# Rescheduling the transposes of the first batch's rows across the last attention unit and the start of the FFN phase

A Trainium2 kernel in raw Bass, reviewed for correctness before it was run.

## The reference

~~~python
import numpy as np
import jax
import jax.numpy as jnp
def _softmax(x, axis=-1):
    return jax.nn.softmax(x, axis=axis)
def _gelu(x):
    return jax.nn.gelu(x, approximate=True)
def _silu(x):
    return jax.nn.silu(x)
def _sigmoid(x):
    return jax.nn.sigmoid(x)
def _layernorm(x, axis=-1, eps=1e-05):
    m = jnp.mean(x, axis=axis, keepdims=True)
    v = jnp.var(x, axis=axis, keepdims=True)
    return (x - m) / jnp.sqrt(v + eps)
def _scatter_add(tgt, idx, src, axis=0):
    return tgt.at[idx].add(src)
def _segment_sum(src, seg, n):
    return jax.ops.segment_sum(src, seg, n)
kernel_name = 'mk_sandwich_d1_jaxref_r8_91a45b'
def setup_inputs(seed: int=0):
    np.random.seed(seed)
    _w = jnp.asarray
    def _L0_attn_setup():
        import jax, jax.numpy as jnp
        import numpy as np
        HIDDEN = 512
        NH = 32
        NKV = 8
        HD = 128
        GS = 128
        BASE = 10000.0
        B, S = (2, 256)
        def _dequant(codes, scales):
            w = codes.astype(jnp.float32) - 8.0
            return w * jnp.repeat(scales, GS, axis=0)
        def _rope(x):
            s, d = (x.shape[2], x.shape[3])
            pos = jnp.arange(s, dtype=jnp.float32)
            inv_freq = 1.0 / BASE ** (jnp.arange(0, d, 2, dtype=jnp.float32) / d)
            f = pos[:, None] * inv_freq[None, :]
            cos = jnp.cos(f)[None, None]
            sin = jnp.sin(f)[None, None]
            xe = x[..., ::2]
            xo = x[..., 1::2]
            re = xe * cos - xo * sin
            ro = xo * cos + xe * sin
            return jnp.stack([re, ro], axis=-1).reshape(x.shape)
        key = jax.random.key(seed)
        ks = jax.random.split(key, 9)
        def codes(k, i, o):
            return jax.random.randint(k, (i, o), 0, 16, dtype=jnp.int32)
        def scales(k, i, o):
            return jax.random.uniform(k, (i // GS, o), dtype=jnp.float32) * 0.02
        return {'hidden_states': jax.random.normal(ks[0], (B, S, HIDDEN), jnp.float32), 'q_codes': codes(ks[1], HIDDEN, NH * HD), 'q_scales': scales(ks[2], HIDDEN, NH * HD), 'k_codes': codes(ks[3], HIDDEN, NKV * HD), 'k_scales': scales(ks[4], HIDDEN, NKV * HD), 'v_codes': codes(ks[5], HIDDEN, NKV * HD), 'v_scales': scales(ks[6], HIDDEN, NKV * HD), 'o_codes': codes(ks[7], NH * HD, HIDDEN), 'o_scales': scales(ks[8], NH * HD, HIDDEN)}
    _L0_attn_in = _L0_attn_setup()
    def _L0_ffn_setup():
        import jax, jax.numpy as jnp
        import numpy as np
        D_MODEL = 512
        D_FF = 1376
        def _dequant_linear(x, w_int, scale):
            return jnp.einsum('bsd,fd->bsf', x, w_int.astype(x.dtype)) * scale
        key = jax.random.key(seed)
        ks = jax.random.split(key, 7)
        x = jax.random.normal(ks[0], (2, 256, D_MODEL), dtype=jnp.float32)
        gate_w = jax.random.randint(ks[1], (D_FF, D_MODEL), -127, 127, dtype=jnp.int32)
        up_w = jax.random.randint(ks[2], (D_FF, D_MODEL), -127, 127, dtype=jnp.int32)
        down_w = jax.random.randint(ks[3], (D_MODEL, D_FF), -127, 127, dtype=jnp.int32)
        gate_s = jax.random.uniform(ks[4], (D_FF,), dtype=jnp.float32) * 0.01 + 0.001
        up_s = jax.random.uniform(ks[5], (D_FF,), dtype=jnp.float32) * 0.01 + 0.001
        down_s = jax.random.uniform(ks[6], (D_MODEL,), dtype=jnp.float32) * 0.01 + 0.001
        return {'x': x, 'gate_w': gate_w, 'gate_s': gate_s, 'up_w': up_w, 'up_s': up_s, 'down_w': down_w, 'down_s': down_s}
    _L0_ffn_in = _L0_ffn_setup()
    _d = {'L0_attn_hidden_states': _L0_attn_in['hidden_states'], 'L0_attn_q_codes': _L0_attn_in['q_codes'], 'L0_attn_q_scales': _L0_attn_in['q_scales'], 'L0_attn_k_codes': _L0_attn_in['k_codes'], 'L0_attn_k_scales': _L0_attn_in['k_scales'], 'L0_attn_v_codes': _L0_attn_in['v_codes'], 'L0_attn_v_scales': _L0_attn_in['v_scales'], 'L0_attn_o_codes': _L0_attn_in['o_codes'], 'L0_attn_o_scales': _L0_attn_in['o_scales'], 'L0_ffn_gate_w': _L0_ffn_in['gate_w'], 'L0_ffn_gate_s': _L0_ffn_in['gate_s'], 'L0_ffn_up_w': _L0_ffn_in['up_w'], 'L0_ffn_up_s': _L0_ffn_in['up_s'], 'L0_ffn_down_w': _L0_ffn_in['down_w'], 'L0_ffn_down_s': _L0_ffn_in['down_s']}
    _x0 = _d['L0_attn_hidden_states']
    _d['L0_attn_hidden_states'] = jax.random.normal(jax.random.fold_in(jax.random.key(seed), 1), (4, 512, 512), dtype=_x0.dtype)
    del _x0
    return _d
def reference(L0_attn_hidden_states, L0_attn_q_codes, L0_attn_q_scales, L0_attn_k_codes, L0_attn_k_scales, L0_attn_v_codes, L0_attn_v_scales, L0_attn_o_codes, L0_attn_o_scales, L0_ffn_gate_w, L0_ffn_gate_s, L0_ffn_up_w, L0_ffn_up_s, L0_ffn_down_w, L0_ffn_down_s):
    def _L0_attn_ref(hidden_states, q_codes, q_scales, k_codes, k_scales, v_codes, v_scales, o_codes, o_scales):
        import jax, jax.numpy as jnp
        import numpy as np
        HIDDEN = 512
        NH = 32
        NKV = 8
        HD = 128
        GS = 128
        BASE = 10000.0
        B, S = (2, 256)
        def _dequant(codes, scales):
            w = codes.astype(jnp.float32) - 8.0
            return w * jnp.repeat(scales, GS, axis=0)
        def _rope(x):
            s, d = (x.shape[2], x.shape[3])
            pos = jnp.arange(s, dtype=jnp.float32)
            inv_freq = 1.0 / BASE ** (jnp.arange(0, d, 2, dtype=jnp.float32) / d)
            f = pos[:, None] * inv_freq[None, :]
            cos = jnp.cos(f)[None, None]
            sin = jnp.sin(f)[None, None]
            xe = x[..., ::2]
            xo = x[..., 1::2]
            re = xe * cos - xo * sin
            ro = xo * cos + xe * sin
            return jnp.stack([re, ro], axis=-1).reshape(x.shape)
        b, s, _ = hidden_states.shape
        q = hidden_states @ _dequant(q_codes, q_scales)
        k = hidden_states @ _dequant(k_codes, k_scales)
        v = hidden_states @ _dequant(v_codes, v_scales)
        q = q.reshape(b, s, NH, HD).transpose(0, 2, 1, 3)
        k = k.reshape(b, s, NKV, HD).transpose(0, 2, 1, 3)
        v = v.reshape(b, s, NKV, HD).transpose(0, 2, 1, 3)
        q = _rope(q)
        k = _rope(k)
        rf = NH // NKV
        k = jnp.repeat(k, rf, axis=1)
        v = jnp.repeat(v, rf, axis=1)
        scale = HD ** (-0.5)
        causal = jnp.tril(jnp.ones((s, s), dtype=bool))
        mask = jnp.where(causal, 0.0, -jnp.inf).astype(q.dtype)
        scores = jnp.einsum('bhqd,bhkd->bhqk', q, k) * scale + mask[None, None]
        attn = jax.nn.softmax(scores, axis=-1)
        out = jnp.einsum('bhqk,bhkd->bhqd', attn, v)
        out = out.transpose(0, 2, 1, 3).reshape(b, s, NH * HD)
        return out @ _dequant(o_codes, o_scales)
    def _L0_ffn_ref(x, gate_w, gate_s, up_w, up_s, down_w, down_s):
        import jax, jax.numpy as jnp
        import numpy as np
        D_MODEL = 512
        D_FF = 1376
        def _dequant_linear(x, w_int, scale):
            return jnp.einsum('bsd,fd->bsf', x, w_int.astype(x.dtype)) * scale
        gate = jax.nn.silu(_dequant_linear(x, gate_w, gate_s))
        up = _dequant_linear(x, up_w, up_s)
        h = gate * up
        return _dequant_linear(h, down_w, down_s)
    x = L0_attn_hidden_states
    x = x + _layernorm(_L0_attn_ref(_layernorm(x, axis=-1), L0_attn_q_codes, L0_attn_q_scales, L0_attn_k_codes, L0_attn_k_scales, L0_attn_v_codes, L0_attn_v_scales, L0_attn_o_codes, L0_attn_o_scales), axis=-1)
    x = x + _layernorm(_L0_ffn_ref(_layernorm(x, axis=-1), L0_ffn_gate_w, L0_ffn_gate_s, L0_ffn_up_w, L0_ffn_up_s, L0_ffn_down_w, L0_ffn_down_s), axis=-1)
    return x
_drawn_inputs = setup_inputs
def setup_inputs(seed=0):
    import zlib
    import numpy as np
    out = dict(_drawn_inputs(seed))
    spreads = {}
    factors = {}
    for name, (base, spread) in spreads.items():
        noise = np.random.default_rng([zlib.crc32(name.encode()), seed]).standard_normal(out[name].shape)
        drawn = base * np.exp(spread * noise) if base else spread * noise
        out[name] = jnp.asarray(drawn.astype(out[name].dtype))
    for name, factor in factors.items():
        out[name] = (out[name] * factor).astype(out[name].dtype)
    return out
~~~

## The kernel before

This version passed the check below.

Parts that the change does not touch are left out, as marked.

~~~python
from contextlib import ExitStack
import concourse.bass as bass
from concourse import mybir
F32 = mybir.dt.float32
F16 = mybir.dt.float16
I32 = mybir.dt.int32
ALU = mybir.AluOpType
ACT = mybir.ActivationFunctionType
AX = mybir.AxisListType.X
P = 128
NB, S, D = 4, 512, 512
NH, NKV, HD = 32, 8, 128
GS = 128
HG = NH // NKV
KT = D // P
TT = S // P
NT = NB * TT
UNITS = NKV * NB
QW, KW = HG * HD, HD
GW = QW + 2 * KW
DFF = 1376
FT = -(-DFF // P)
FLAST = DFF - (FT - 1) * P
EPS = 1e-5
X_UP = 16.0
W_UP = 1024.0
P_UP = 4096.0
O_UP = 16.0
H_DOWN = 1.0 / 16.0
QK_UP = 16.0
SCORE_SCALE = float(HD) ** -0.5 / (QK_UP * QK_UP)
MASKED = 32768.0
GROUPS = ((3,), (2,), (1, 0))
NG = len(GROUPS)
S_AT = {3: (0, 0), 2: (1, 0), 1: (2, 0), 0: (2, 256)}
T_AT = {3: (0, 0), 2: (1, 0), 1: (0, 0), 0: (0, 256)}
P_AT = {3: 0, 2: 512, 1: 896, 0: 1152}
PW = 1280
DONE = (1, 2, 4)
FULL = (("K",), ("V", "Q0"), ("Q1",), ("Q2", "Q3"))
LAST = (("Y0",), ("Y1", "X0"), ("Y2", "X1"), ("Y3", "X2"))
START = ("K", "V", "Q0", "Q1", "Q2", "Q3")
def sequence(slots):
    return tuple(x for pieces in slots for x in ("O0", "O1", "O2") + pieces + ("O3",))
def made(U, r, h, slots, back=0):
    if h < back:
        U, r, h, slots = U - 1, 1 - r, h + HG, FULL
    names, result = sequence(slots), []
    for piece in slots[h - back]:
        if piece[0] in "KVQ":
            at = names.index(piece)
            upto = [name for name in names[:at + 1] if name[0] in "KVQ"]
            result.append((U + 1, 1 - r, piece, at % 2, pieces_before(U) + len(upto),
                           act_before(U) + sum(map(act_takes, upto))))
    return result
def pieces_before(U):
    return len(START) * (U + 1)
def outs_before(U):
    return 16 * U - 4
def act_takes(piece):
    return 1 if piece == "V" else 2
def act_before(U):
    return 11 * (U + 1)
def rope_index(V, piece):
    return 5 * V + (0 if piece == "K" else 1 + int(piece[1]))
def after(eng, sem, value):
    if isinstance(value, int) and value <= 0:
        return
    eng.wait_ge(sem, value)
def flat(ap):
    return ap.rearrange("p a w -> p (a w)")
def layer(nc, x, w_codes, w_scales, o_codes, o_scales,
          gate_t, gate_s, up_t, up_s, down_t, down_s, cos_t, sin_t, ident_in, mask_in, out):
    ctx = ExitStack()
    with ctx:
        def sem(name):
            return ctx.enter_context(nc.semaphore(name))
        def psum(name, shape):
            return ctx.enter_context(nc.psum_tensor(name, shape, F32))
        def sb(name, shape, dt, where=ctx):
            return where.enter_context(nc.sbuf_tensor(name, shape, dt))
        ps_s = psum("ps_s", [P, 3, 512])
        ps_o = psum("ps_o", [P, 512])
        ps_t = psum("ps_t", [P, 2, 512])
        ps_p = psum("ps_p", [P, 2, 512])
        gu_bank = [ps_s[:, 0, :], ps_s[:, 1, :], ps_s[:, 2, :], ps_o[:, :]]
        row_bank = [ps_t[:, 0, :], ps_t[:, 1, :], ps_o[:, :]]
        y = sb("y", [P, NB, KT, S], F32)
        x_hi = sb("x_hi", [P, KT, NB * S], F16)
        x_lo = sb("x_lo", [P, KT, NB * S], F16)
        ffn_w = sb("ffn_w", [P, 2 * KT * DFF + FT * D], F16)
        gate_w = ffn_w[:, 0:KT * DFF].rearrange("p (k f) -> p k f", k=KT)
        up_w = ffn_w[:, KT * DFF:2 * KT * DFF].rearrange("p (k f) -> p k f", k=KT)
        down_w = ffn_w[:, 2 * KT * DFF:].rearrange("p (k d) -> p k d", k=FT)
        xs = ffn_w[:, 0:2 * NT * D].bitcast(F32).rearrange("p (t d) -> p t d", d=D)
        gate_f = sb("gate_f", [P, FT], F32)
        up_f = sb("up_f", [P, FT], F32)
        down_f = sb("down_f", [P, D], F32)
        ident = sb("ident", [P, P], F32)
        stats = sb("stats", [P, 4, 6], F32)
        mv = sb("mv", [P, 4, 2], F32)
        ve = sb("ve", [P, 4], F32)
        rstd = sb("rstd", [P, 4], F32)
        minus_half = sb("minus_half", [P, 4], F32)
        swap = sb("swap", [P, 2, S], F32)
        rot = sb("rot", [P, 2, S], F32)
        xres, xn = swap, rot
        att = ctx.enter_context(ExitStack())
# ... lines 109 to 194 left out
        m_rstd = sem("m_rstd")
        y_read = sem("y_read")
        m_res = sem("m_res")
        m_xn = sem("m_xn")
        m_xt = sem("m_xt")
        m_xhi = sem("m_xhi")
        m_xlo = sem("m_xlo")
        g_ps = sem("g_ps")
        u_ps = sem("u_ps")
# ... lines 204 to 212 left out
        def w_product(n):
            return prob[:, n % 2, 0:GW] if isinstance(n, int) and n < KT else w_val[:, :]
        block = ctx.enter_context(nc.Block())
        @block.sync
        def _(sp):
# ... lines 218 to 230 left out
            def load_o(m, buf):
                after(sp, o_cent, m - 1)
                sp.sem_inc(sp_passed)
                H = m & (NH - 1)
# ... lines 235 to 280 left out
        def _(pool):
# ... lines 282 to 326 left out
            def power(q):
                pool.wait_ge(m_ve, q + 1)
                pool.tensor_tensor(rstd[:, q % 4:q % 4 + 1], ve[:, q % 4:q % 4 + 1], minus_half[:, 0:1],
                                   ALU.pow).then_inc(m_rstd, 1)
            def unit(U, r, slots, last=False, first=False):
                for h in range(HG):
                    if not (first and h == 0):
                        for V, vpar, piece, bank, taken, acted in made(U, r, h, slots, 1):
                            if piece != "V":
                                rotate(V, vpar, piece, acted, taken)
                    if last and h:
                        power(2 * h - 1)
                    if not (last and h == HG - 1):
                        normalise(U * HG + h + 1, (h + 1) % 2)
                    if last:
                        power(2 * h)
                    if h == 1 and not last:
                        dequant_w(U + 5, (r + 1) % 2)
            unit(0, 0, FULL, first=True)
# ... lines 346 to 355 left out
            unit(UNITS - 2, 0, FULL)
            unit(UNITS - 1, 1, LAST, last=True)
            for q in range(2 * TT - 1, 3 * NT):
                power(q)
        @block.scalar
        def _(act):
# ... lines 362 to 396 left out
            def start_piece(j):
                take(0, 0, START[j], j % 2, j)
                if j and START[j - 1] != "V":
                    rope_high(0, 0, START[j - 1])
            def exps(n, hp):
# ... lines 402 to 410 left out
            def pt_high(n, g):
                act.wait_ge(t_ps, n * NG + g + 1)
                after(act, ot_ps, n)
                for i in GROUPS[g]:
                    bank, col = T_AT[i]
                    act.activation(pt_hi[:, 0:i + 1, i * P:(i + 1) * P],
                                   ps_t[:, bank, col:col + (i + 1) * P].rearrange("p (j c) -> p j c", j=i + 1),
                                   ACT.Copy).then_inc(pt_hid, 1)
            def ot_high(n, hp):
# ... lines 420 to 422 left out
            def rows_out(t, bank):
                act.wait_ge(y_ps, t + 1)
                act.activation(rows_of(t), bank.rearrange("p (k c) -> p k c", k=KT), ACT.Copy).then_inc(y_read, 1)
            def xn_high(t, bank):
                act.wait_ge(m_xt, t + 1)
                act.activation(x_hi[:, :, t * P:(t + 1) * P], bank.rearrange("p (k c) -> p k c", k=KT),
                               ACT.Copy, scale=X_UP).then_inc(m_xhi, 1)
            act.wait_ge(const_in, 16)
            act.activation(big_id[:, :], ident[:, :], ACT.Copy, scale=MASKED).then_inc(mask_set, 1)
            w_high(0)
            xt_high(0)
            for n in range(1, KT):
                w_high(n)
            start_piece(0)
            start_piece(1)
            xt_high(1)
            start_piece(2)
            start_piece(3)
            xt_high(2)
            act.wait_ge(table_in, 64)
            act.activation(mask[:, :], mask_f[:, :], ACT.Copy, scale=-MASKED).then_inc(mask_set, 1)
            act.mul(wo_scale[:, :, :], wo_scale[:, :, :], 1.0 / O_UP).then_inc(sc_cv, 1)
            o_centre(0, 0)
            w_high(4)
            start_piece(4)
            xt_high(3)
            exps(0, 0)
            start_piece(5)
            o_centre(1, 1)
            rope_high(0, 0, START[-1])
            o_centre(2, 0)
            o_centre(3, 1)
            def ffn_scales():
                act.wait_ge(sc_in, 48)
                act.mul(gate_f[:, :], gate_f[:, :], 1.0 / X_UP).then_inc(sc_cv, 1)
                act.mul(up_f[:, :], up_f[:, :], H_DOWN / X_UP).then_inc(sc_cv, 1)
                act.mul(down_f[:, :], down_f[:, :], 1.0 / H_DOWN).then_inc(sc_cv, 1)
            def unit(U, r, slots, last=False, first=False):
                for h in range(HG):
                    n = U * HG + h
                    if h == 3 and not last:
                        after(act, o_ps, outs_before(U) + 4)
                        o_centre(U + 4, r % 2)
                    pt_high(n, 0)
                    if h == 2 and not last:
                        act.wait_ge(piece_ps, pieces_before(U))
                        w_high(U + 5)
                    pt_high(n, 1)
                    pt_high(n, 2)
                    if not (first and h == 0):
                        for V, vpar, piece, bank, taken, acted in made(U, r, h, slots, 1):
                            if piece != "V":
                                rope_high(V, vpar, piece)
                    if not (last and h == HG - 1):
                        exps(n + 1, (h + 1) % 2)
                    for V, vpar, piece, bank, taken, acted in made(U, r, h, slots):
                        take(V, vpar, piece, bank, taken - 1)
                    for piece in slots[h]:
                        if piece[0] in "XY":
                            (xn_high if piece[0] == "X" else rows_out)(
                                int(piece[1]), ps_p[:, sequence(slots).index(piece) % 2, :])
                    ot_high(n, h % 2)
            unit(0, 0, FULL, first=True)
            unit(1, 1, FULL)
            with act.Fori(1, UNITS // 2 - 1) as p:
                for r in range(2):
                    unit(2 * p + r, r, FULL)
            ffn_scales()
            unit(UNITS - 2, 0, FULL)
            unit(UNITS - 1, 1, LAST, last=True)
            xn_high(TT - 1, ps_t[:, 1, :])
            act.wait_ge(sc_cv, 4)
            def hidden_high(c, f):
                j = c * FT + f
                rows = P if f < FT - 1 else FLAST
                act.wait_ge(hid_done, j + 1)
                after(act, d_ps, c * TT)
                act.activation(h_hi[0:rows, f, :], hid[0:rows, j % 2, :], ACT.Copy).then_inc(h_hid, 1)
            for c in range(NB):
                for f in range(FT):
                    j = c * FT + f
                    rows = P if f < FT - 1 else FLAST
                    if c + 1 < NB and f in (0, 2, 4, 6):
                        rows_out((c + 1) * TT + f // 2, ps_t[:, 0, :])
                    if c + 1 < NB and f in (4, 6, 8, 10):
                        xn_high((c + 1) * TT + (f - 4) // 2, ps_t[:, 1, :])
                    act.wait_ge(g_ps, j + 1)
                    after(act, hid_done, j - 1)
                    act.activation(silu[0:rows, j % 2, :], gu_bank[2 * (j % 2)][0:rows, :], ACT.Silu,
                                   scale=gate_f[0:rows, f:f + 1]).then_inc(silu_done, 1)
                    if f:
                        hidden_high(c, f - 1)
                hidden_high(c, FT - 1)
        @block.tensor
        def _(pe):
            pe.wait_ge(const_in, 16)
            def xt(b):
                for t in range(b * TT, (b + 1) * TT):
                    pe.wait_ge(ln_done, t + 1)
                    after(pe, xt_lo, t - 2)
                    for k in range(KT):
                        mm = pe.transpose(row_bank[t % 3][:, k * P:(k + 1) * P], xs[:, t, k * P:(k + 1) * P], ident[:, :])
                    mm.then_inc(xt_ps, 1)
            def project(V, batch, piece, bank):
                a = QW if piece == "K" else int(piece[1]) * HD
                w0 = ((V >> 2) & 1) * KT
                x0 = batch * S
                for k in range(KT):
                    if isinstance(V, int) and V == 0:
                        pe.wait_ge(w_lod, k + 1)
                    wh, wl = flat(w_hi[:, bass.ds(w0 + k, 1), a:a + HD]), flat(w_lo[:, bass.ds(w0 + k, 1), a:a + HD])
                    xh, xl = x_hi[:, k, x0:x0 + S], x_lo[:, k, x0:x0 + S]
                    pe.matmul(ps_p[:, bank, :], wh, xh, start=(k == 0), stop=False)
                    pe.matmul(ps_p[:, bank, :], wh, xl, start=False, stop=False)
                    mm = pe.matmul(ps_p[:, bank, :], wl, xh, start=False, stop=(k == KT - 1))
                mm.then_inc(piece_ps, 1)
            def project_v(V, batch, bank):
                w0 = ((V >> 2) & 1) * KT
                x0 = batch * S
                a = QW + KW
                for i in range(TT):
                    o = ps_p[:, bank, i * HD:(i + 1) * HD]
                    for k in range(KT):
                        wh, wl = flat(w_hi[:, bass.ds(w0 + k, 1), a:a + HD]), flat(w_lo[:, bass.ds(w0 + k, 1), a:a + HD])
                        xh, xl = (part[:, k, x0 + i * P:x0 + (i + 1) * P] for part in (x_hi, x_lo))
                        pe.matmul(o, xh, wh, start=(k == 0), stop=False)
                        pe.matmul(o, xh, wl, start=False, stop=False)
                        mm = pe.matmul(o, xl, wh, start=False, stop=(k == KT - 1))
                mm.then_inc(piece_ps, 1)
            def output(U, h, hp, nt, bank):
                w = flat(wo[:, bass.ds(((U >> 2) & 1) * HG + h, 1), nt * P:(nt + 1) * P])
                pe.matmul(ps_p[:, bank, :], w, ot_hi[:, hp, :], start=True, stop=False)
                pe.matmul(ps_p[:, bank, :], w, ot_lo[:, hp, :], start=False, stop=True).then_inc(o_ps, 1)
            def scores(n, U, upar, h, g):
                if g == 0:
                    pe.wait_ge(rot_lo, rope_index(U, f"Q{h}") + 1)
                    after(pe, exp_done, n * TT)
                for i in GROUPS[g]:
# ... lines 561 to 570 left out
            def transposes(n, hp, g):
                pe.wait_ge(norm_done, n * TT + DONE[g])
                after(pe, pt_lod, n * TT + DONE[0] if g == 2 else n * TT)
                for i in GROUPS[g]:
                    bank, col = T_AT[i]
                    for j in range(i + 1):
                        mm = pe.transpose(ps_t[:, bank, col + j * P:col + (j + 1) * P],
                                          prob[:, hp, P_AT[i] + j * P:P_AT[i] + (j + 1) * P], ident[:, :])
                mm.then_inc(t_ps, 1)
# ... lines 580 to 590 left out
            def turn_y(t, bank):
# ... lines 592 to 594 left out
                mm.then_inc(y_ps, 1)
            def turn_xn(t, bank):
                pe.wait_ge(m_xn, t + 1)
                for k in range(KT):
# ... lines 599 to 617 left out
            start_piece(5)
            def unit(U, b, slots, last=False, first=False):
                r = b % 2
                names = sequence(slots)
                idx = 0
                def bank_free():
                    if first and idx < 6:
                        return
                    ahead = (sequence(FULL)[-2:] + names)[idx]
                    if idx < 2:
                        outs, pieces = outs_before(U), pieces_before(U)
                    else:
                        outs = outs_before(U) + sum(q[0] == "O" for q in names[:idx - 1])
                        pieces = pieces_before(U) + sum(q[0] in "KVQ" for q in names[:idx - 1])
                    if ahead[0] == "O":
                        after(pe, o_add, outs)
                    elif ahead[0] == "Y":
                        pe.wait_ge(y_read, int(ahead[1]) + 1)
                    elif ahead[0] == "X":
                        pe.wait_ge(m_xlo, int(ahead[1]) + 1)
                    else:
                        pe.wait_ge(piece_dve, pieces)
                def out_tile(n, h, nt):
                    nonlocal idx
                    if not (first and h == 0):
                        bank_free()
                        pe.wait_ge(ot_lod, n)
                        if h == 0:
                            output(U - 1, HG - 1, 1, nt, idx % 2)
                        else:
                            pe.wait_ge(o_cent, U + 4)
                            output(U, h - 1, (h - 1) % 2, nt, idx % 2)
                    idx += 1
                for h in range(HG):
                    n = U * HG + h
                    more = not (last and h == HG - 1)
                    nxt = (n + 1, U, r, h + 1) if h < HG - 1 else (n + 1, U + 1, (r + 1) % 2, 0)
                    if more:
                        scores(*nxt, 0)
                    if first and h == 0:
                        pe.wait_ge(xt_lo, NT)
                    transposes(n, h % 2, 0)
                    transposes(n, h % 2, 1)
                    if more:
                        scores(*nxt, 1)
                    out_tile(n, h, 0)
                    out_tile(n, h, 1)
                    if more:
                        scores(*nxt, 2)
                    transposes(n, h % 2, 2)
                    out_tile(n, h, 2)
                    for piece in slots[h]:
                        bank_free()
                        bank = ps_p[:, idx % 2, :]
                        if piece[0] == "Y":
                            turn_y(int(piece[1]), bank)
                        elif piece[0] == "X":
                            turn_xn(int(piece[1]), bank)
                        else:
                            pe.wait_ge(w_lod, U + 5)
                            if piece == "V":
                                project_v(U + 1, (b + 1) % NB, idx % 2)
                            else:
                                project(U + 1, (b + 1) % NB, piece, idx % 2)
                        idx += 1
                    out_tile(n, h, 3)
                    attend(n, U, r)
            unit(0, 0, FULL, first=True)
            unit(1, 1, FULL)
            with pe.Fori(0, UNITS // NB - 1) as p:
                for i in range(NB):
                    unit(NB * p + 2 + i, (2 + i) % NB, FULL)
            unit(UNITS - 2, NB - 2, FULL)
            unit(UNITS - 1, NB - 1, LAST, last=True)
            outs = outs_before(UNITS) + KT
            def last_output():
                pe.wait_ge(ot_lod, UNITS * HG)
                pe.wait_ge(m_xlo, 3)
                for nt in range(KT):
                    pe.wait_ge(o_add, outs - 4 + max(0, nt - 1))
                    output(UNITS - 1, HG - 1, 1, nt, nt % 2)
            turn_xn(TT - 1, ps_t[:, 1, :])
            pe.wait_ge(ffn_in, 64)
            for c in range(NB):
                for f in range(FT):
                    j = c * FT + f
                    rows = P if f < FT - 1 else FLAST
                    if c + 1 < NB and f in (0, 2, 4, 6):
                        t = (c + 1) * TT + f // 2
                        pe.wait_ge(y_read, t)
                        if t == (NB - 1) * TT:
                            pe.wait_ge(o_add, outs)
                        turn_y(t, ps_t[:, 0, :])
                    if c + 1 < NB and f in (4, 6, 8, 10):
                        t = (c + 1) * TT + (f - 4) // 2
                        pe.wait_ge(m_xlo, t)
                        turn_xn(t, ps_t[:, 1, :])
                    if f == 0:
                        pe.wait_ge(m_xlo, (c + 1) * TT)
                    after(pe, silu_done, j - 1)
                    after(pe, hid_done, j - 1)
                    for w, bank, done in ((gate_w, 2 * (j % 2), g_ps), (up_w, 2 * (j % 2) + 1, u_ps)):
                        o = gu_bank[bank][0:rows, :]
                        for k in range(KT):
                            wk = w[:, k, f * P:f * P + rows]
                            pe.matmul(o, wk, x_hi[:, k, c * S:(c + 1) * S], start=(k == 0), stop=False)
                            mm = pe.matmul(o, wk, x_lo[:, k, c * S:(c + 1) * S], start=False, stop=(k == KT - 1))
                        mm.then_inc(done, 1)
                    if j == 0:
                        last_output()
                for i in range(TT):
                    t = c * TT + i
                    after(pe, z_done, t - 1)
                    if t < 2:
                        pe.wait_ge(o_add, outs)
                    for f in range(FT):
                        rows = P if f < FT - 1 else FLAST
                        w = down_w[0:rows, f, :]
                        if i == 0:
                            pe.wait_ge(h_lod, c * FT + f + 1)
                        pe.matmul(ps_p[:, t % 2, :], h_hi[0:rows, f, i * P:(i + 1) * P], w, start=(f == 0), stop=False)
                        mm = pe.matmul(ps_p[:, t % 2, :], h_lo[0:rows, f, i * P:(i + 1) * P], w,
                                       start=False, stop=(f == FT - 1))
                    mm.then_inc(d_ps, 1)
        @block.vector
        def _(dve):
            def w_low(n):
                dve.wait_ge(w_hid, n + 1)
                at = bass.ds(n & (2 * KT - 1), 1)
                dve.scalar_tensor_tensor(flat(w_lo[:, at, :]), w_product(n), W_UP, flat(w_hi[:, at, :]),
                                         ALU.mult, ALU.subtract).then_inc(w_lod, 1)
            def dequant(n):
                dve.wait_ge(w_in[n % 2], 32 * (n // 2 + 1))
                after(dve, w_lod, n - 1)
                dve.scalar_tensor_tensor(w_product(n), w_code[:, n % 2, :], -8.0, w_scale[:, n % 2, :],
                                         ALU.add, ALU.mult).then_inc(w_prod, 1)
            def norm_stats(b):
                for i in range(TT):
                    dve.wait_ge(x_in[b], 16) if b else dve.wait_ge(x0_in[i], 16)
                    dve.bn_stats(stats[:, i, :], xs[:, b * TT + i, :]).then_inc(ln_stat, 1)
                for i in range(TT):
                    dve.wait_ge(ln_stat, 2 * TT * b + TT)
                    dve.bn_aggr(mv[:, i, :], stats[:, i, :]).then_inc(ln_stat, 1)
                dve.wait_ge(ln_stat, 2 * TT * (b + 1))
                dve.tensor_scalar(ve[:, :], mv[:, :, 1], EPS, None, ALU.add).then_inc(ln_ve, 1)
            def norm_rows(b):
                dve.wait_ge(ln_rstd, b + 1)
                for i in range(TT):
                    t = b * TT + i
# ... lines 767 to 789 left out
            def start_piece(j):
                if j == 0:
                    dve.wait_ge(table_in, 64)
                take(0, 0, START[j], j % 2, sum(map(act_takes, START[:j + 1])))
                if j and START[j - 1] != "V":
                    rope_low(0, 0, START[j - 1])
            def add_output(U, b, h, nt, bank, n):
# ... lines 797 to 813 left out
            def pt_low(n, g):
                dve.wait_ge(pt_hid, n * TT + DONE[g])
                for i in GROUPS[g]:
                    bank, col = T_AT[i]
                    dve.tensor_tensor(pt_lo[:, 0:i + 1, i * P:(i + 1) * P],
                                      ps_t[:, bank, col:col + (i + 1) * P].rearrange("p (j c) -> p j c", j=i + 1),
                                      pt_hi[:, 0:i + 1, i * P:(i + 1) * P], ALU.subtract).then_inc(pt_lod, 1)
            def ot_low(n, hp):
                dve.wait_ge(ot_hid, n + 1)
                dve.scalar_tensor_tensor(ot_lo[:, hp, :], ps_o[:, :], O_UP / P_UP, ot_hi[:, hp, :],
# ... lines 824 to 872 left out
            def rows_first(t):
                dve.wait_ge(y_read, t + 1)
                statistics(rows_of(t))
            def rows_add(t):
                q = newest()
                link(dve.tensor_scalar(rows_of(t), rows_of(t), mv[:, q, 0:1], rstd[:, q:q + 1],
                                       ALU.subtract, ALU.mult))
                dve.wait_ge(res_in[t % 2], 16 * (t // 2 + 1))
                dve.tensor_tensor(rows_of(t), rows_of(t), xres[:, t % 2, :].rearrange("p (k c) -> p k c", k=KT),
                                  ALU.add).then_inc(m_res, 1)
                dve.wait_ge(m_res, t + 1)
                statistics(rows_of(t))
            def to_xn(t):
                q = newest()
                after(dve, m_xt, t - 1)
                dve.tensor_scalar(xn[:, t % 2, :].rearrange("p (k c) -> p k c", k=KT), rows_of(t), mv[:, q, 0:1],
                                  rstd[:, q:q + 1], ALU.subtract, ALU.mult).then_inc(m_xn, 1)
            def xn_low(t, bank):
                dve.wait_ge(m_xhi, t + 1)
                dve.scalar_tensor_tensor(x_lo[:, :, t * P:(t + 1) * P], bank.rearrange("p (k c) -> p k c", k=KT), X_UP,
                                         x_hi[:, :, t * P:(t + 1) * P], ALU.mult, ALU.subtract).then_inc(m_xlo, 1)
            def unit(U, b, slots, last=False, first=False):
                r = b % 2
                names = sequence(slots)
                def out_tile(h, nt):
                    at = [i for i, name in enumerate(names) if name == f"O{nt}"][h]
                    before = outs_before(U) + h * KT + nt
                    if h:
                        add_output(U, b, h - 1, nt, at % 2, before)
                    elif not first:
                        add_output(U - 1, (b - 1) % NB, HG - 1, nt, at % 2, before)
                for h in range(HG):
                    n = U * HG + h
                    hp = (h + 1) % 2
                    more = not (last and h == HG - 1)
                    taken_now = made(U, r, h, slots)
                    early = taken_now[:-1] if len(slots[h]) == 2 and not last else []
                    if more:
                        maxima(n + 1, hp, 0)
                    pt_low(n, 0)
                    out_tile(h, 0)
                    out_tile(h, 1)
                    if more:
                        maxima(n + 1, hp, 1)
                        maxima(n + 1, hp, 2)
                        bias(n + 1, hp)
                    out_tile(h, 2)
                    if last and h:
                        rows_add(h - 1)
                    pt_low(n, 1)
                    pt_low(n, 2)
                    if not (first and h == 0):
                        for V, vpar, piece, bank, taken, acted in made(U, r, h, slots, 1):
                            if piece != "V":
                                rope_low(V, vpar, piece)
                    if last and h:
                        to_xn(h - 1)
                    if more:
                        invert(n + 1, hp)
                    if h == 3 and not last:
                        w_low(U + 5)
                    for V, vpar, piece, bank, taken, acted in early:
                        take(V, vpar, piece, bank, acted)
                    if last:
                        rows_first(h)
                    for piece in slots[h]:
                        if piece[0] == "X":
                            xn_low(int(piece[1]), ps_p[:, names.index(piece) % 2, :])
                    out_tile(h, 3)
                    for V, vpar, piece, bank, taken, acted in taken_now[len(early):]:
                        take(V, vpar, piece, bank, acted)
                    if last and h == HG - 1:
                        rows_add(h)
                        to_xn(h)
                    ot_low(n, h % 2)
            unit(0, 0, FULL, first=True)
            unit(1, 1, FULL)
            with dve.Fori(0, UNITS // NB - 1) as p:
                for i in range(NB):
                    unit(NB * p + 2 + i, (2 + i) % NB, FULL)
            unit(UNITS - 2, NB - 2, FULL)
            unit(UNITS - 1, NB - 1, LAST, last=True)
            def hidden_low(c, f):
                j = c * FT + f
                rows = P if f < FT - 1 else FLAST
                dve.wait_ge(h_hid, j + 1)
                dve.tensor_tensor(h_lo[0:rows, f, :], hid[0:rows, j % 2, :], h_hi[0:rows, f, :],
                                  ALU.subtract).then_inc(h_lod, 1)
            xn_low(TT - 1, ps_t[:, 1, :])
            dve.wait_ge(sc_cv, 4)
            def finish(t):
                i = t % TT
                q = newest()
                link(dve.tensor_scalar(z[:, i, :], z[:, i, :], mv[:, q, 0:1], rstd[:, q:q + 1],
                                       ALU.subtract, ALU.mult))
                zi = z[:, i, :].rearrange("p (k c) -> p k c", k=KT)
                dve.tensor_tensor(zi, zi, rows_of(t), ALU.add).then_inc(out_rdy, 1)
            for c in range(NB):
                for f in range(FT):
                    j = c * FT + f
                    rows = P if f < FT - 1 else FLAST
                    if c + 1 < NB and f in (4, 6, 8, 10):
                        xn_low((c + 1) * TT + (f - 4) // 2, ps_t[:, 1, :])
                    dve.wait_ge(silu_done, j + 1)
                    dve.wait_ge(u_ps, j + 1)
                    after(dve, h_lod, j - 1)
                    dve.scalar_tensor_tensor(hid[0:rows, j % 2, :], gu_bank[2 * (j % 2) + 1][0:rows, :],
                                             up_f[0:rows, f:f + 1], silu[0:rows, j % 2, :],
                                             ALU.mult, ALU.mult).then_inc(hid_done, 1)
                    if f:
                        hidden_low(c, f - 1)
                    if j == 0:
                        for nt in range(KT):
                            add_output(UNITS - 1, NB - 1, HG - 1, nt, nt % 2, outs_before(UNITS) + nt)
                    if c + 1 < NB:
                        t = (c + 1) * TT + f // 2
                        if f in (2, 4, 6, 8):
                            to_xn(t - 1)
                        if f in (0, 2, 4, 6):
                            rows_first(t)
                        if f in (1, 3, 5, 7):
                            rows_add(t)
                hidden_low(c, FT - 1)
                for i in range(TT):
                    t = c * TT + i
                    dve.wait_ge(d_ps, t + 1)
                    after(dve, out_dma[i], 16 * c)
                    dve.tensor_tensor(z[:, i, :], ps_p[:, t % 2, :], down_f[:, :], ALU.mult).then_inc(z_done, 1)
                    dve.wait_ge(z_done, t + 1)
                    statistics(z[:, i, :])
                    finish(t)
def rope_tables():
    import numpy as np
    f32 = np.float32
    inv = f32(1.0) / f32(10000.0) ** (np.arange(0, HD, 2, dtype=f32) / f32(HD))
    angle = np.arange(S, dtype=f32)[:, None] * inv[None, :]
    up = f32(QK_UP / (X_UP * W_UP))
    cos, sin = np.cos(angle).T * up, np.sin(angle).T * up
    return np.concatenate([cos, cos]).astype(f32), np.concatenate([-sin, sin]).astype(f32)
def halves(a):
    import numpy as np
    r, c = a.shape
    return np.ascontiguousarray(a.reshape(r, c // HD, HD // 2, 2).transpose(0, 1, 3, 2).reshape(r, c))
def by_group(*arrays):
    import numpy as np
    return np.concatenate([a.reshape(a.shape[0], NKV, -1).transpose(1, 0, 2) for a in arrays], axis=2)
def by_partition(scales):
    import numpy as np
    return np.pad(scales, (0, FT * P - DFF)).reshape(FT, P).T
def kernel(**inputs):
    import numpy as np
    import concourse.bacc as bacc
    from concourse.bass_utils import run_bass_kernel_spmd
    given = {k.replace("L0_", "").replace("attn_", "").replace("ffn_", ""): np.asarray(v) for k, v in inputs.items()}
    cos, sin = rope_tables()
    arrays = {
# ... lines 1029 to 1041 left out
    args = [nc.dram_tensor(k, v.shape, mybir.dt.from_np(v.dtype), kind="ExternalInput").ap() for k, v in arrays.items()]
    out = nc.dram_tensor("out", (NB, S, D), F32, kind="ExternalOutput").ap()
# ... lines 1044 to 1046 left out
~~~

## The change

The last attention unit also turns the first batch's attention output into rows (the Y pieces) and turns the normalised rows back for the FFN (the X pieces). The change gives X0 and X1 each about one more head of slack after its Y piece. X2 moves out of the unit and joins X3 after it, each in its own bank of `ps_t`. On the vector engine the final `ot_low` now comes before the last `to_xn`, so the last output product can start earlier, and `last_output` waits on the piece that now holds the bank it reuses.

~~~diff
--- before.py
+++ after.py
@@ -37,9 +37,9 @@
 P_AT = {3: 0, 2: 512, 1: 896, 0: 1152}
 PW = 1280
 DONE = (1, 2, 4)
 FULL = (("K",), ("V", "Q0"), ("Q1",), ("Q2", "Q3"))
-LAST = (("Y0",), ("Y1", "X0"), ("Y2", "X1"), ("Y3", "X2"))
+LAST = (("Y0",), ("Y1",), ("X0", "Y2"), ("X1", "Y3"))
 START = ("K", "V", "Q0", "Q1", "Q2", "Q3")
 def sequence(slots):
     return tuple(x for pieces in slots for x in ("O0", "O1", "O2") + pieces + ("O3",))
 def made(U, r, h, slots, back=0):
@@ -489,8 +489,9 @@
                     unit(2 * p + r, r, FULL)
             ffn_scales()
             unit(UNITS - 2, 0, FULL)
             unit(UNITS - 1, 1, LAST, last=True)
+            xn_high(TT - 2, ps_t[:, 0, :])
             xn_high(TT - 1, ps_t[:, 1, :])
             act.wait_ge(sc_cv, 4)
             def hidden_high(c, f):
                 j = c * FT + f
@@ -691,12 +692,13 @@
             unit(UNITS - 1, NB - 1, LAST, last=True)
             outs = outs_before(UNITS) + KT
             def last_output():
                 pe.wait_ge(ot_lod, UNITS * HG)
-                pe.wait_ge(m_xlo, 3)
+                pe.wait_ge(y_read, TT)
                 for nt in range(KT):
                     pe.wait_ge(o_add, outs - 4 + max(0, nt - 1))
                     output(UNITS - 1, HG - 1, 1, nt, nt % 2)
+            turn_xn(TT - 2, ps_t[:, 0, :])
             turn_xn(TT - 1, ps_t[:, 1, :])
             pe.wait_ge(ffn_in, 64)
             for c in range(NB):
                 for f in range(FT):
@@ -942,10 +944,11 @@
                     for V, vpar, piece, bank, taken, acted in taken_now[len(early):]:
                         take(V, vpar, piece, bank, acted)
                     if last and h == HG - 1:
                         rows_add(h)
+                    ot_low(n, h % 2)
+                    if last and h == HG - 1:
                         to_xn(h)
-                    ot_low(n, h % 2)
             unit(0, 0, FULL, first=True)
             unit(1, 1, FULL)
             with dve.Fori(0, UNITS // NB - 1) as p:
                 for i in range(NB):
@@ -957,8 +960,9 @@
                 rows = P if f < FT - 1 else FLAST
                 dve.wait_ge(h_hid, j + 1)
                 dve.tensor_tensor(h_lo[0:rows, f, :], hid[0:rows, j % 2, :], h_hi[0:rows, f, :],
                                   ALU.subtract).then_inc(h_lod, 1)
+            xn_low(TT - 2, ps_t[:, 0, :])
             xn_low(TT - 1, ps_t[:, 1, :])
             dve.wait_ge(sc_cv, 4)
             def finish(t):
                 i = t % TT
~~~

## The check

The check is the build for the chip, then a run in the instruction-level simulator with its race detector on. The run must end, and the outputs must be finite and agree with the reference within bounds. The ways it can end:

A. it passes
B. a data race: two accesses to the same memory (SBUF, PSUM or DRAM) that nothing orders, a PSUM bank conflict among them
C. a semaphore race: a wait that different increments can meet, or an increment or clear that is not ordered with a wait and can change what the wait sees
D. deadlock or hang: instructions wait on each other for ever, whether the build finds the cycle, the simulator stops, or the run times out
E. NaN or inf turns up in an output or on the way
F. wrong values: finite, but they differ from the reference by more than the check allows
G. a read of memory that was never written or still holds another tile's data, or an access out of bounds
H. the build refuses the kernel: no space, an operand or instruction that the hardware rules do not allow, or a check of the builder such as low-precision accumulation
I. the chip stops the program with an error

## The review, before the run

**Piece positions and `ps_p` banks.** The new sequence has 22 entries: Y0 at 3, Y1 at 8, X0 at 13, Y2 at 14, X1 at 19, Y3 at 20 and the final O3 at 21. PE counts `idx`, while ACT and DVE use `sequence(slots).index(piece) % 2`, `names.index(piece) % 2` and the O positions. All agree: X0 and X1 in bank 1, Y2 and Y3 in bank 0.

`bank_free` looks two entries back in the same list. O3 of head 2 waits `m_xlo` 1, O0 of head 3 waits `y_read` 3, and the final O3 waits `m_xlo` 2. Safe.

**`last_output`.** Bank 0 last held Y3, which only ACT reads, and `pe.wait_ge(y_read, TT)` covers it. Bank 1 last held the final O3, covered by `o_add >= outs - 4`. For nt 2 and 3 the wait rises by `nt - 1`. The replaced wait is right for the new parity.

**Deadlock in heads 2 and 3.**
- X0 needs `m_xn` 1, from `to_xn(0)` in DVE head 1. X1 needs `m_xn` 2, from `to_xn(1)` in DVE head 2.
- PE and ACT both handle X before Y in these slots.
- DVE waits for Y in `rows_first(h)`, then runs `xn_low`, which releases the O3 that PE is holding back.
- `to_xn(2)` needs `m_xt` 1 and `to_xn(3)` needs `m_xt` 2. Both come from PE pieces that do not depend on them.
- The moved `ot_low` needs `ot_hid`, which comes through `attend` and does not need `to_xn(3)`. No cycle.

**Counts.** `m_xt`, `m_xhi` and `m_xlo` still rise in the order t = 0, 1, 2, 3. The order of the statistics is unchanged, so Pool's `power(q)` calls still match.

**`xn` buffers.** Slot 0 is rewritten by `to_xn(2)` after `m_xt` 1, and slot 1 by `to_xn(3)` after `m_xt` 2. Safe.

**Entering `ps_t` bank 0 with X2.** The last probability transposes there are group 2 of n = 127. `attend` needs every `pt_lo` block and precedes `turn_xn(TT - 2, ps_t[:, 0, :])` on PE. The body of `attend` is not shown, but it cannot compute without that data.

**Leaving `ps_t` bank 0: the least trusted place.** X2 is read by ACT in `xn_high(TT - 2, ps_t[:, 0, :])` and by DVE in `xn_low(TT - 2, ps_t[:, 0, :])`. The next PE writer of that bank is the FFN loop at c = 0, f = 0, with t = 4:

`pe.wait_ge(y_read, t)` and then `turn_y(t, ps_t[:, 0, :])`.

- `y_read` reaches 4 when ACT finishes `rows_out(3)`. That happens inside the last unit, before `ot_high` and before `xn_high(2)`, so it says nothing about X2.
- `turn_xn(3)` waits `m_xn` 4, which DVE raises in `to_xn(3)`. DVE issues that before `xn_low(2)`.
- `ffn_in` concerns the weight DMAs.
- The wait that would cover the readers, `pe.wait_ge(m_xlo, (c + 1) * TT)` under `if f == 0`, stands after this `turn_y`.

Nothing shown therefore orders ACT's and DVE's reads of X2 before PE overwrites the bank with row block 4 of y. DVE starts `xn_low(2)` right after `to_xn(3)`. That same event frees PE to run four transposes and go on to `turn_y(4)`, so the two may overlap in practice. The Trainium skill's PSUM page says such cross-engine access to one bank and quadrant is not arbitrated and raises a collision error.

Before the change, bank 0 held only attention transposes at this point, so `y_read`, together with `attend` earlier on PE, was enough. The three hidden lines of `turn_y` would have to hold an `m_xlo` wait to close this. They most likely hold only the transpose loop, since the callers place that function's waits.

**Bank 1.** `turn_xn(4)` waits `m_xlo` 4, so X3 is safe.

**Numerics, shapes, dtypes.** Unchanged. If the overwrite lands early, `x_hi` or `x_lo` for row block 2 takes wrong values, but the unordered access comes first.

A 4%, B 90%, C 1%, D 2%, E 0.5%, F 2%, G 0.3%, H 0.1%, I 0.1%.

Forecast: B

## The result

The version failed with a data race.

~~~text
PsumBankConflict: PSUM bank conflict (core 0): PE WRITE(ps_t) and the earlier Activation READ(ps_t) both use PSUM bank 4, partitions 0-31, and nothing orders them: the earlier instruction is Activation instruction #1764 and engine PE is only synchronized with Activation instructions through #1763. Two engines may not access one 2048-byte PSUM bank within the same 32-partition quadrant at the same time, reads included and whether or not their bytes overlap (here partitions 0-127 on Activation and 0-127 on PE): the bank is one single-ported RAM per partition and the hardware does not arbitrate. On trn2 the NEFF runs to completion and NRT reports TRAINIUM_NC_ERROR_TYPE_PSUM_COLLISION (NRT_EXEC_COMPLETED_WITH_ERR, code 1004), a colliding read can return corrupted data and a colliding Activation or DVE write is mostly dropped; measured for every pairing of a PE write, an Activation read or write and a DVE read or write in one block, clean across quadrants and across banks. Order the two with a semaphore wait, or put them on different banks. (neuron-cc's scheduler fences such pairs, in a pass concourse does not run; Tile serializes the accesses to each PSUM bank.)
Prior Instruction I-1858 : ACT Activation wait:S[m_xt]>=3 out=[dt.float16@x_hi_set+256:[[8192, 128], [2048, 4], [1, 128]]] in=[dt.float32@ps_t_set:[[1024, 128], [1, 512]], 0, 16, 0] func=ActivationFunctionType.Copy  update:S[m_xhi]++1
Current Instruction I-7076 :  PE Matmult wait:S[y_read]>=4 out=[dt.float32@ps_t_set:[[1024, 128], [1, 128]]] in=[dt.float32@ident_set:[[128, 128], [1, 128]], dt.float32@y_set+2048:[[8192, 128], [1, 128]]] start_tensor_calc=True stop_tensor_calc=True is_transpose=True tile_size=(128, 128) tile_position=(0, 0) 
~~~

## The repair

A later version passed the same check. Against the failing version:

~~~diff
--- before.py
+++ after.py
@@ -698,30 +698,30 @@
                     pe.wait_ge(o_add, outs - 4 + max(0, nt - 1))
                     output(UNITS - 1, HG - 1, 1, nt, nt % 2)
             turn_xn(TT - 2, ps_t[:, 0, :])
             turn_xn(TT - 1, ps_t[:, 1, :])
             pe.wait_ge(ffn_in, 64)
             for c in range(NB):
                 for f in range(FT):
                     j = c * FT + f
                     rows = P if f < FT - 1 else FLAST
+                    if f == 0:
+                        pe.wait_ge(m_xlo, (c + 1) * TT)
                     if c + 1 < NB and f in (0, 2, 4, 6):
                         t = (c + 1) * TT + f // 2
                         pe.wait_ge(y_read, t)
                         if t == (NB - 1) * TT:
                             pe.wait_ge(o_add, outs)
                         turn_y(t, ps_t[:, 0, :])
                     if c + 1 < NB and f in (4, 6, 8, 10):
                         t = (c + 1) * TT + (f - 4) // 2
                         pe.wait_ge(m_xlo, t)
                         turn_xn(t, ps_t[:, 1, :])
-                    if f == 0:
-                        pe.wait_ge(m_xlo, (c + 1) * TT)
                     after(pe, silu_done, j - 1)
                     after(pe, hid_done, j - 1)
                     for w, bank, done in ((gate_w, 2 * (j % 2), g_ps), (up_w, 2 * (j % 2) + 1, u_ps)):
                         o = gu_bank[bank][0:rows, :]
                         for k in range(KT):
                             wk = w[:, k, f * P:f * P + rows]
                             pe.matmul(o, wk, x_hi[:, k, c * S:(c + 1) * S], start=(k == 0), stop=False)
                             mm = pe.matmul(o, wk, x_lo[:, k, c * S:(c + 1) * S], start=False, stop=(k == KT - 1))
                         mm.then_inc(done, 1)
~~~

## Which parts matter

Each of these was run through the same check:

- only the part of the repair at lines 707 to 707 (from `if c + 1 < NB and f in (0, 2, 4, 6):`) of the failing version: passed the check
- only the part of the repair at lines 717 to 718 (from `if f == 0:`) of the failing version: failed with a data race, as before

## Why

**The fault.** The change added a user to bank 0 of `ps_t` just before a reuse of that bank, and left the wait at the reuse as it was.

After the last unit, PE now runs `turn_xn(TT - 2, ps_t[:, 0, :])`, which is X2. Two engines read it:
- ACT in `xn_high(TT - 2, ps_t[:, 0, :])`, which raises `m_xhi`;
- DVE in `xn_low(TT - 2, ps_t[:, 0, :])`, which waits for `m_xhi` 3 and raises `m_xlo` to 3.

The next PE write to that bank is in the FFN loop at c = 0, f = 0, where t = 4: `pe.wait_ge(y_read, t)`, then `turn_y(t, ps_t[:, 0, :])`.

`y_read` reaches 4 with `rows_out(3)`. ACT issues that inside the last unit, before `xn_high(2)`, so the wait is met whether or not X2 has been read.

The other PE waits in between do not help. `turn_xn(3)` waits for `m_xn` 4, from `to_xn(3)`, which DVE issues before `xn_low(2)`. `ffn_in` concerns loads. The wait that covers both readers, `pe.wait_ge(m_xlo, (c + 1) * TT)`, stood below the `turn_y` call.

**The message.** With `ps_s` taking three banks and `ps_o` one, PSUM bank 4 is `ps_t` bank 0.
- The ACT instruction waits `m_xt >= 3`, writes `x_hi` at offset 256 = 2 × 128 and updates `m_xhi`. It is `xn_high(2)`.
- The PE instruction is a transpose that waits `y_read >= 4` and reads `y` at offset 2048 = 4 × 512, the start of batch 1. It is the first transpose of `turn_y(4)`.
- PE is synchronised through ACT instruction #1763 and the read is #1764. This fits `to_xn(3)` now following `ot_low`, which waits for `ot_high`, the ACT step just before `xn_high(2)`. The number itself is not counted out here.

DVE's read in `xn_low(2)` is unordered by the same reasoning. The tool stopped at the ACT read.

Before the change, this bank held only attention transposes at that point. The old `y_read` wait, together with `attend` earlier on PE, was enough: that version passed. X3 was already alone in bank 1, whose next writer, `turn_xn(4)`, waits for `m_xlo` 4.

**The repair.** It moves the `m_xlo` wait above `turn_y`. At c = 0 it asks for 4:
- `xn_low(2)` and `xn_low(3)` are the third and fourth increments, so DVE has finished with X2;
- each waits for the matching `m_xhi`, so ACT has finished too.

This orders the real accesses; it does not merely silence the check. No cycle arises: both `xn_low` calls stand before DVE's FFN loop, and both `xn_high` calls before ACT's.

The part runs decide which lines count. The inserted wait at line 707, with the old one kept, passed. Removing the old wait at lines 717 to 718 alone failed as before. The removal is therefore only the tidying away of a duplicate.

For c > 0 the earlier wait is not needed for bank 0, because the previous trips put only Y pieces there and `y_read` covers them. For bank 0 alone a wait for `m_xlo` 3 before `turn_y(4)` would suffice (not run).

The new `LAST`, the `last_output` wait and the `ot_low` move are unchanged in the passing version, so they are not at fault.

The evidence does not settle whether values would actually have been spoiled in the failing version.

## On a chip

It could do harm on a chip: the Trainium skill's PSUM page says that a PE write meeting an ACT or DVE read in one bank and quadrant is not arbitrated, ends with status 1004 and can give the reader wrong data. By the code, an early `turn_y(4)` could also replace X2 before it is read, so that row block 2 of `x_hi` or `x_lo` would be wrong. Whether the two overlap on a given run depends on timing, which nothing shown measures.

## The review in hindsight

The forecast was right, and it named the exact pair the tool reported: ACT's read of X2 in `ps_t` bank 0 against PE's `turn_y(4)`.

The deciding step was to ask what the existing wait proves for the new occupant: "`y_read` reaches 4 when ACT finishes `rows_out(3)`", which comes before `xn_high(2)`, "so it says nothing about X2". It then went through the other PE waits in between and noticed that the covering `m_xlo` wait "stands after this `turn_y`". The repair moves that very wait.

On this race it left one point open, the hidden lines of `turn_y`. Its reading that the callers place that function's waits was borne out: the reported PE transpose carries only `y_read >= 4`, and one wait placed in the caller cured the race.

## What to carry to other kernels

When a piece of work moves to another PSUM bank, find the next writer of that bank and ask whether its wait is raised by the new readers or still by the old ones. A count that was enough for the former occupant can be met before the new occupant has been read. The position of a wait matters as well as its presence: here the right wait stood a few lines below the write it had to guard. Check every reading engine. Where the wait rests on a semaphore raised by the last reader alone, as `m_xlo` is here, check that this reader itself waits for the earlier ones.
